# A change to a kernel

A Trainium2 kernel in raw Bass for eight cores. Each change is traced through the code before it is run; then its result is given, and at the end why.

## The inputs

The reference program's inputs, by name, type and shape, before any split over the cores:

~~~text
L0_attn_hidden_states: float32 [4, 2048, 2048]
L0_attn_Wq: float32 [2048, 2048]
L0_attn_bq: float32 [2048]
L0_attn_Wk: float32 [512, 2048]
L0_attn_bk: float32 [512]
L0_attn_Wv: float32 [512, 2048]
L0_attn_bv: float32 [512]
L0_attn_Wo: float32 [2048, 2048]
L0_ffn_down_w: float32 [2048, 1024]
L0_ffn_down_b: float32 [1024]
L0_ffn_up_w: float32 [1024, 2048]
L0_ffn_up_b: float32 [2048]
L0_ffn_router_w: float32 [2048, 8]
L0_ffn_router_b: float32 [8]
L0_ffn_shared_w1: float32 [1024, 1024]
L0_ffn_shared_b1: float32 [1024]
L0_ffn_shared_w2: float32 [1024, 1024]
L0_ffn_shared_b2: float32 [1024]
L0_ffn_core_w: float32 [2048, 2048]
L0_ffn_core_b: float32 [2048]
L0_ffn_e0_w1: float32 [1024, 1024]
L0_ffn_e0_b1: float32 [1024]
L0_ffn_e0_w2: float32 [1024, 1024]
L0_ffn_e0_b2: float32 [1024]
L0_ffn_e1_w1: float32 [1024, 2048]
L0_ffn_e1_b1: float32 [2048]
L0_ffn_e1_w2: float32 [2048, 1024]
L0_ffn_e1_b2: float32 [1024]
L0_ffn_e2_w1: float32 [1024, 3072]
L0_ffn_e2_b1: float32 [3072]
L0_ffn_e2_w2: float32 [3072, 1024]
L0_ffn_e2_b2: float32 [1024]
L0_ffn_e3_w1: float32 [1024, 4096]
L0_ffn_e3_b1: float32 [4096]
L0_ffn_e3_w2: float32 [4096, 1024]
L0_ffn_e3_b2: float32 [1024]
L0_ffn_e4_w1: float32 [1024, 1024]
L0_ffn_e4_b1: float32 [1024]
L0_ffn_e4_w2: float32 [1024, 1024]
L0_ffn_e4_b2: float32 [1024]
L0_ffn_e5_w1: float32 [1024, 2048]
L0_ffn_e5_b1: float32 [2048]
L0_ffn_e5_w2: float32 [2048, 1024]
L0_ffn_e5_b2: float32 [1024]
L0_ffn_e6_w1: float32 [1024, 3072]
L0_ffn_e6_b1: float32 [3072]
L0_ffn_e6_w2: float32 [3072, 1024]
L0_ffn_e6_b2: float32 [1024]
L0_ffn_e7_w1: float32 [1024, 4096]
L0_ffn_e7_b1: float32 [4096]
L0_ffn_e7_w2: float32 [4096, 1024]
L0_ffn_e7_b2: float32 [1024]
~~~

## The kernel

This version passes the check below.

~~~python
import numpy as np
import ml_dtypes
import concourse.bass as bass
import concourse.mybir as mybir
from concourse.bass_utils import run_bass_kernel_spmd
F32 = mybir.dt.float32
BF16 = mybir.dt.bfloat16
I32 = mybir.dt.int32
AF = mybir.ActivationFunctionType
ALU = mybir.AluOpType
AX = mybir.AxisListType
HID = 2048
T = 1024
L = 1024
NE = 8
HE = [1024, 2048, 3072, 4096, 1024, 2048, 3072, 4096]
NCH = [h // 128 for h in HE]
CH_BASE = np.cumsum([0] + NCH).tolist()
NCH_TOT = sum(NCH)
EPS_ATTN = 1e-6
EPS_LN = 1e-5
CAP = [448, 320, 256, 192, 448, 320, 256, 192]
STRIDE = 1032
GROUPS = [(e, g) for e in range(NE) for g in range(HE[e] // 1024)]
NG = len(GROUPS)
WQ0, WO0, DN0, SW1, CO0 = 2, 6, 10, 12, 13
EX0 = 17
SW2 = EX0 + 2 * NG
UP0 = SW2 + 1
NBLK = UP0 + 2
class Count:
    def __init__(self, handle):
        self.h = handle
        self.v = 0
class Lane:
    def __init__(self, count):
        self.count = count
        self.q = []
        self.seen = {}
    def after(self, *toks):
        for tok in toks:
            if tok is None:
                continue
            c, val = tok
            if self.seen.get(id(c), 0) >= val:
                continue
            self.seen[id(c)] = val
            self.q.append(lambda eng, h=c.h, val=val: eng.wait_ge(h, val))
    def do(self, fn, *toks):
        self.after(*toks)
        self.q.append(fn)
    def step(self, fn, *toks):
        self.after(*toks)
        c = self.count
        c.v += 1
        self.q.append(lambda eng, h=c.h: fn(eng).then_inc(h, 1))
        return (c, c.v)
    def dma(self, c, out, in_, *toks):
        self.after(*toks)
        c.v += 16
        self.q.append(lambda eng, h=c.h: eng.dma_start(out, in_).then_inc(h, 16))
        return (c, c.v)
    def branch(self, count):
        kept = (self.q, self.seen, self.count)
        self.q, self.seen, self.count = [], dict(self.seen), count
        return kept
    def join(self, kept, flag):
        body = self.q
        self.q, self.seen, self.count = kept
        def run_if(eng):
            reg = eng.value_load(flag)
            with eng.If(reg > 0):
                for it in body:
                    it(eng)
        self.q.append(run_if)
    def run(self, eng):
        for it in self.q:
            it(eng)
def build_nc():
    C = CAP
    nc = bass.Bass("TRN2", target_bir_lowering=False,
                   detect_race_conditions=False)
    def din(name, shape, dt=F32):
        return nc.dram_tensor(name, list(shape), dt, kind="ExternalInput")
    wts = din("wts", (NBLK, 4, 128, 2048))
    x4 = din("x4", (4, 4, 128, 2048))
    bq_t = din("bq_t", (128, 16))
    bk_b = din("bk_b", (128, 512))
    bv_b = din("bv_b", (128, 512))
    down_b_t = din("down_b_t", (128, 8))
    up_b_t = din("up_b_t", (128, 16))
    core_b_t = din("core_b_t", (128, 16))
    b1_t = din("b1_t", (128, NCH_TOT + 8))
    b2all = din("b2all", (9, L))
    rw32 = din("rw32", (128, 512))
    rb_b = din("rb_b", (128, 64))
    cst_f = din("cst_f", (128, 488))
    cst_h = din("cst_h", (128, 384), BF16)
    sel_h = din("sel_h", (48, 2048), BF16)
    out = nc.dram_tensor("out", [HID, T], F32, kind="ExternalOutput")
    xg = nc.dram_tensor("xg", [NE * STRIDE, L], BF16, kind="Internal")
    yd = nc.dram_tensor("yd", [NE * STRIDE, L], F32, kind="Internal")
    import contextlib
    stx = contextlib.ExitStack()
    def sb(name, shape, dt):
        return stx.enter_context(nc.sbuf_tensor(name, list(shape), dt))
    def cnt(name):
        return Count(stx.enter_context(nc.semaphore(name)))
    bank = [stx.enter_context(nc.psum_tensor(f"bk{i}", [128, 512], F32))
            for i in range(8)]
    bankh = [b.bitcast(BF16) for b in bank]
    rA = sb("rA", (128, 16384), F32)
    rB = sb("rB", (128, 8192), F32)
    rC = sb("rC", (128, 8192), F32)
    rD = sb("rD", (128, 4096), F32)
    rE = sb("rE", (128, 4096), F32)
    rS = sb("rS", (128, 4096), F32)
    ms = sb("ms", (128, 6144), F32)
    smx = sb("smx", (128, 528), F32)
    def hv(t):
        return t[:].bitcast(BF16)
    slot = {
        "A0": hv(rA)[:, 0:8192], "A1": hv(rA)[:, 8192:16384],
        "A2": hv(rA)[:, 16384:24576], "A3": hv(rA)[:, 24576:32768],
        "B0": hv(rB)[:, 0:8192], "B1": hv(rB)[:, 8192:16384],
        "C0": hv(rC)[:, 0:8192], "C1": hv(rC)[:, 8192:16384],
        "D": hv(rD), "E": hv(rE), "S": hv(rS),
    }
    cin = {k: [cnt(f"c{k}_{q}") for q in range(4)] for k in slot}
    bqs = sb("bqs", (128, 16), F32)
    dbs = sb("dbs", (128, 8), F32)
    ubs = sb("ubs", (128, 16), F32)
    cbs = sb("cbs", (128, 16), F32)
    bsum = sb("bsum", (128, 16), F32)
    b1s = sb("b1s", (128, NCH_TOT + 8), F32)
    rbb = sb("rbb", (128, 64), F32)
    cf = sb("cf", (128, 488), F32)
    ch = sb("ch", (128, 384), BF16)
    epsc = sb("epsc", (128, 1), F32)
    wc = sb("wc", (128, 256), BF16)
    gat = sb("gat", (128, 16), F32)
    slt = sb("slt", (128, 16), I32)
    flg = sb("flg", (128, 1), I32)
    matf = cf[:, 0:128]
    selr = cf[:, 128:136]
    w8c = cf[:, 136:200]
    nct = cf[:, 200:264]
    sbase = cf[:, 264:336]
    capc = cf[:, 336:344]
    wct = cf[:, 344:472]
    idb = ch[:, 0:128]
    trib = ch[:, 128:256]
    oneb = ch[:, 256:384]
    kvaug = hv(smx)[:, 0:520]
    ksel = hv(smx)[:, 520:776]
    rws = smx[:, 0:512]
    def msl(a, n=512):
        return ms[:, a:a + n]
    cPE, cAC, cDV, cPO = cnt("cPE"), cnt("cAC"), cnt("cDV"), cnt("cPO")
    c_ld = cnt("c_ld")
    c_zf = cnt("c_zf")
    c_sel = cnt("c_sel")
    c_rw = cnt("c_rw")
    c_xr = [cnt(f"c_xr{i}") for i in range(4)]
    c_sc = cnt("c_sc")
    c_lx = [cnt(f"c_lx{i}") for i in range(4)]
    c_ys = [cnt(f"c_ys{i}") for i in range(4)]
    c_ga = [cnt(f"c_ga{i}") for i in range(2)]
    c_rr = cnt("c_rr")
    c_out = cnt("c_out")
    pe, ac, dv, po, sp = Lane(cPE), Lane(cAC), Lane(cDV), Lane(cPO), Lane(None)
    def load(name, blk, *free):
        po.after(*free)
        return [po.dma(cin[name][q], slot[name][:, q * 2048:(q + 1) * 2048],
                       wts.ap()[blk, q]) for q in range(4)]
    bfree = [None] * 8
    def mm(o, lt, r, a, z, skip=False):
        return lambda e: e.matmul(o, lt, r, start=a, stop=z,
                                  skip_group_check=skip)
    def tp(o, i, idn):
        return lambda e: e.transpose(o, i, idn)
    def act(o, i, f, bias=None, scale=None):
        kw = {}
        if bias is not None:
            kw["bias"] = bias
        if scale is not None:
            kw["scale"] = scale
        return lambda e: e.activation(o, i, f, **kw)
    def tt(o, a, b, op):
        return lambda e: e.tensor_tensor(o, a, b, op)
    def ts(o, a, s1, s2, o1, o2=None):
        if o2 is None:
            return lambda e: e.tensor_scalar(o, a, s1, None, o1)
        return lambda e: e.tensor_scalar(o, a, s1, s2, o1, o2)
    def stt(o, a, s, b, o1, o2):
        return lambda e: e.scalar_tensor_tensor(o, a, s, b, o1, o2)
    def cp(o, i):
        return lambda e: e.tensor_copy(o, i)
    def mset(o, val):
        return lambda e: e.memset(o, val)
    wk, xb, wv = [], [[], [], [], []], []
    for q in range(4):
        cs = slice(q * 2048, (q + 1) * 2048)
        wk.append(po.dma(cin["D"][q], slot["D"][:, cs], wts.ap()[0, q]))
        xb[2].append(po.dma(cin["A2"][q], slot["A2"][:, cs], x4.ap()[2, q]))
        wv.append(po.dma(cin["E"][q], slot["E"][:, cs], wts.ap()[1, q]))
    for b in (3, 0, 1):
        for q in range(4):
            cs = slice(q * 2048, (q + 1) * 2048)
            xb[b].append(po.dma(cin[f"A{b}"][q], slot[f"A{b}"][:, cs],
                                x4.ap()[b, q]))
    bkb, bvb = msl(0), msl(512)
    for s_, d_ in [(bk_b, bkb), (bv_b, bvb), (bq_t, bqs[:]), (down_b_t, dbs[:]),
                   (up_b_t, ubs[:]), (core_b_t, cbs[:]), (b1_t, b1s[:]),
                   (rb_b, rbb[:]), (cst_f, cf[:]), (cst_h, ch[:])]:
        t_ld = sp.dma(c_ld, d_, s_.ap())
    sel = ms[0:48, 4096:5120].bitcast(BF16)
    t_sel = sp.dma(c_sel, sel, sel_h.ap())
    zy = rC[:, 0:1024]
    zt = hv(rC)[:, 0:1024]
    dv.do(mset(epsc[:, 0:1], EPS_LN))
    t_zm = dv.step(mset(zy, 0.0))
    for e in range(NE):
        for r0 in range(0, C[e], 128):
            t_zf = sp.dma(c_zf, xg.ap()[e * STRIDE + r0:e * STRIDE + r0 + 128, :],
                          zt, t_zm)
    skr = [hv(rB)[:, i * 512:(i + 1) * 512] for i in range(8)]
    vr = [hv(rB)[:, 4096 + i * 520:4096 + (i + 1) * 520] for i in range(8)]
    ones4d = hv(rB)[:, 4096:4096 + 8 * 520].rearrange(
        "p (s g c) -> p s g c", g=4, c=130)[:, :, :, 128:130]
    t_one = dv.step(mset(ones4d, 1.0))
    t1 = [msl(1024), msl(1536)]
    t2 = [msl(2048), msl(2560)]
    t3 = [msl(3072), msl(3584)]
    t_sk = [None] * 16
    t_kv = [None] * 16
    t3_tok = [None, None]
    t2_tok = [None, None]
    def kv_evict(s, kb, vb, tk, tv):
        i = s % 2
        ring_free = t_kv[s - 8] if s >= 8 else None
        dv.after(t_ld)
        a = dv.step(tt(t1[i], bank[kb][:], bkb, ALU.add), tk)
        bfree[kb] = a
        m = dv.step(ts(t2[i], t1[i], 0.0, None, ALU.min), a, t2_tok[i])
        x = ac.step(act(t3[i], t2[i], AF.Exp), m, t3_tok[i])
        t2_tok[i] = x
        vd = vr[s % 8].rearrange("p (g c) -> p g c", c=130)[:, :, 0:128]
        v = dv.step(tt(vd, bank[vb][:].rearrange("p (g c) -> p g c", c=128),
                       bvb.rearrange("p (g c) -> p g c", c=128), ALU.add),
                    tv, ring_free, t_one)
        bfree[vb] = v
        t_sk[s] = dv.step(stt(skr[s % 8], t1[i], 0.0, t3[i], ALU.max, ALU.add),
                          x)
        t3_tok[i] = t_sk[s]
    def kv_state(s):
        pe.after(t_sk[s])
        if s == 0:
            pe.after(bfree[6], bfree[7])
        for g in range(4):
            f = mm(bank[6 + g // 2][:, (g % 2) * 130:(g % 2) * 130 + 129],
                   skr[s % 8][:, g * 128:(g + 1) * 128],
                   vr[s % 8][:, g * 130:g * 130 + 129],
                   s == 0 and g % 2 == 0, s == 15, True)
            if g == 3:
                t_kv[s] = pe.step(f)
            else:
                pe.do(f)
    xs = lambda b, jc, s: slot[f"A{b}"][:, jc * 512 + s * 128:
                                        jc * 512 + s * 128 + 128]
    wkc = lambda jc: slot["D"][:, jc * 512:(jc + 1) * 512]
    wvc = lambda jc: slot["E"][:, jc * 512:(jc + 1) * 512]
    tks, tvs = [None] * 4, [None] * 4
    for q in range(4):
        for wsl, wt, b0, tt_ in ((wkc, wk, 0, tks), (wvc, wv, 4, tvs)):
            pe.after(wt[q], xb[2][q])
            for s in range(4):
                for jc in range(4 * q, 4 * q + 4):
                    f = mm(bank[b0 + s][:], xs(2, jc, s), wsl(jc),
                           jc == 0, jc == 15)
                    if jc == 15:
                        tt_[s] = pe.step(f)
                    else:
                        pe.do(f)
    t_x2done = tvs[3]
    for s in range(4):
        kv_evict(s, s, 4 + s, tks[s], tvs[s])
    kv_next = 0
    t_x3done = None
    for n, b in enumerate((3, 0, 1)):
        pe.after(*xb[b])
        for s4 in range(4):
            s = 4 + 4 * n + s4
            kb = 2 * (s % 3)
            toks = []
            for wsl, bi in ((wkc, kb), (wvc, kb + 1)):
                pe.after(bfree[bi])
                for jc in range(16):
                    f = mm(bank[bi][:], xs(b, jc, s4), wsl(jc), jc == 0, jc == 15)
                    if jc == 15:
                        toks.append(pe.step(f))
                    else:
                        pe.do(f)
            kv_evict(s, kb, kb + 1, toks[0], toks[1])
            while kv_next <= s - 3:
                kv_state(kv_next)
                kv_next += 1
            if s == 7:
                t_x3done = toks[1]
    t_kvw = toks[1]
    sp.after(t_x2done)
    for e in range(NE):
        for r0 in range(C[e], STRIDE, 128):
            m = min(128, STRIDE - r0)
            t_zf = sp.dma(c_zf, yd.ap()[e * STRIDE + r0:e * STRIDE + r0 + m, :],
                          zy[0:m, :])
    QS = ["S", "A2", "A3", "C1"]
    wq = [None] * 4
    wq[0] = load("S", WQ0)
    wq[3] = load("C1", WQ0 + 3)
    wq[1] = load("A2", WQ0 + 1, t_x2done)
    wq[2] = load("A3", WQ0 + 2, t_x3done)
    OS = ["D", "E", "S", "B0"]
    wo = [None] * 4
    wo[0] = load("D", WO0, t_kvw)
    wo[1] = load("E", WO0 + 1, t_kvw)
    sq = lambda th, h: slot[f"B{th}"][:, h * 512:(h + 1) * 512]
    at = lambda th, h: slot[f"C{th}"][:, h * 512:(h + 1) * 512]
    rdn = [ms[0:48, 5120:5376].bitcast(BF16), ms[0:48, 5376:5632].bitcast(BF16)]
    rcp = ms[0:16, 5632:6144]
    bcs = [msl(0), msl(512)]
    dv.do(mset(ms[0:48, 5120:5632], 0.0))
    t_sq = [[None] * 16, [None] * 16]
    t_rd = [None, None]
    t_bcs = [None, None]
    t_ksel = None
    def kv_finish():
        for g in range(4):
            c = dv.step(cp(kvaug[:, g * 130:g * 130 + 129],
                           bank[6 + g // 2][:, (g % 2) * 130:(g % 2) * 130 + 129]),
                        t_kv[15])
        z = dv.step(mset(ksel, 0.0))
        bfree[6] = bfree[7] = c
        dv.after(z, c)
        for h in range(16):
            g = h // 4
            k = dv.step(cp(ksel[:, 17 * h:17 * h + 1],
                           kvaug[:, g * 130 + 128:g * 130 + 129]))
        return k
    def den_mm(th, h):
        pe.after(t_sq[th][h], t_ksel)
        if h == 0:
            pe.after(bfree[6 + th])
        f = mm(bank[6 + th][0:16, :], ksel[:, h * 16:h * 16 + 16], sq(th, h),
               h == 0, h == 15)
        return pe.step(f)
    def rden(th, tok):
        a = dv.step(ts(rcp, bank[6 + th][0:16, :], EPS_ATTN, None, ALU.add), tok)
        bfree[6 + th] = a
        b = dv.step(lambda e: e.reciprocal(rcp, rcp), a)
        c = dv.step(cp(rdn[th][0:16, :], rcp), b)
        t_rd[th] = dv.step(tt(rdn[th][32:48, :], rcp, rdn[th][0:16, :],
                              ALU.subtract), c)
    def attn_head(th, h):
        b = pe.step(mm(bank[5][:], sel[:, h * 128:(h + 1) * 128], rdn[th],
                       True, True), t_rd[th], t_sel, bfree[5])
        n = pe.step(mm(bank[4][:], kvaug[:, (h // 4) * 130:(h // 4) * 130 + 128],
                       sq(th, h), True, True), bfree[4])
        c = ac.step(act(bcs[h % 2], bank[5][:], AF.Copy), b, t_bcs[h % 2])
        bfree[5] = c
        t = dv.step(tt(at(th, h), bank[4][:], bcs[h % 2], ALU.mult), n, c, t_zf,
                    q_last[3])
        bfree[4] = t_bcs[h % 2] = t
        return n, t
    t_at = [[None] * 16, [None] * 16]
    t1_tok = [None, None]
    q_last = [None] * 4
    nq = 0
    for th in range(2):
        for f_ in range(16):
            bi = nq % 3
            i = nq % 2
            blk = f_ // 4
            pe.after(bfree[bi], wq[blk][f_ % 4], *xb[th])
            for jc in range(16):
                f = mm(bank[bi][:],
                       slot[QS[blk]][:, (f_ % 4) * 2048 + jc * 128:
                                     (f_ % 4) * 2048 + jc * 128 + 128],
                       slot[f"A{th}"][:, jc * 512:(jc + 1) * 512],
                       jc == 0, jc == 15)
                if jc == 15:
                    tq = pe.step(f)
                else:
                    pe.do(f)
            if th == 1 and f_ % 4 == 3:
                q_last[blk] = tq
            if th == 0 and f_ == 0:
                while kv_next < 16:
                    kv_state(kv_next)
                    kv_next += 1
                t_ksel = kv_finish()
            r = ac.step(act(t1[i], bank[bi][:], AF.Relu, bias=bqs[:, f_:f_ + 1]),
                        tq, t1_tok[i], t3_tok[i])
            m = dv.step(ts(t2[i], bank[bi][:], bqs[:, f_:f_ + 1], 0.0, ALU.add,
                           ALU.min), r, t2_tok[i])
            bfree[bi] = m
            x = ac.step(act(t3[i], t2[i], AF.Exp), m, t3_tok[i])
            t2_tok[i] = x
            ring_free = t_kv[15]
            t_sq[th][f_] = dv.step(tt(sq(th, f_), t1[i], t3[i], ALU.add), x,
                                   ring_free)
            t1_tok[i] = t3_tok[i] = t_sq[th][f_]
            nq += 1
            if f_ >= 2:
                td = den_mm(th, f_ - 2)
            if th == 1 and f_ >= 1:
                t_at[0][f_ - 1] = attn_head(0, f_ - 1)
        if th == 0:
            pend = [14, 15]
            for h in pend:
                td = den_mm(0, h)
            rden(0, td)
    t_at[0][15] = attn_head(0, 15)
    for h in (14, 15):
        td = den_mm(1, h)
    rden(1, td)
    t_qdone = tq
    wo[2] = load("S", WO0 + 2, q_last[0])
    wo[3] = load("B0", WO0 + 3, t_at[0][15][0], t_kv[15])
    y1 = lambda th, oc: rA[:, th * 8192 + oc * 512:th * 8192 + oc * 512 + 512]
    x2b = lambda th, oc: slot[f"B{1 - th}"][:, oc * 512:(oc + 1) * 512]
    gx2 = lambda th, oc: slot[f"C{th}"][:, oc * 512:(oc + 1) * 512]
    xr = [[rA[:, 12288 + i * 512:12288 + (i + 1) * 512] for i in range(4)],
          [msl(1024 + i * 512) for i in range(4)]]
    S1 = [rA[:, 14336:14848], msl(4096)]
    S2 = [rA[:, 14848:15360], msl(4608)]
    sqt = [msl(3072), msl(3584)]
    mean, rstd = msl(0), msl(512)
    tmp = [msl(5120), msl(5632)]
    t_sqt = [t3_tok[0], t3_tok[1]]
    t_xr = [None] * 4
    t_stat = [None, None]
    t_x2 = [[None] * 16, [None] * 16]
    t_x2b = [[None] * 16, [None] * 16]
    t_gx2 = [[None] * 16, [None] * 16]
    t_tmp = [None, None]
    t_mr = None
    wo_done = [[None] * 4, [None] * 4]
    def ln_stats(s1, s2, toks, after_mean):
        a = pe.step(mm(bank[6][:], matf, s1, True, True), bfree[6], *toks)
        b = pe.step(mm(bank[7][:], matf, s2, True, True), bfree[7])
        c = dv.step(cp(mean, bank[6][:]), a, after_mean)
        d = dv.step(tt(rstd, mean, mean, ALU.mult), c)
        e = dv.step(tt(rstd, bank[7][:], rstd, ALU.subtract), b, d)
        bfree[6], bfree[7] = c, e
        f = ac.step(act(rstd, rstd, AF.Sqrt, bias=epsc[:, 0:1]), e)
        return dv.step(lambda en: en.reciprocal(rstd, rstd), f), b
    def ln1_tile(th, oc):
        i = oc % 2
        a = dv.step(tt(tmp[i], y1(th, oc), mean, ALU.subtract), t_stat[th],
                    t_tmp[i])
        b = dv.step(tt(y1(th, oc), tmp[i], rstd, ALU.mult), a)
        t_tmp[i] = b
        t_x2[th][oc] = b
        t_x2b[th][oc] = ac.step(act(x2b(th, oc), y1(th, oc), AF.Copy), b,
                                wo_done[1][3] if th == 1 else t_at[1][15][0])
        t_gx2[th][oc] = ac.step(act(gx2(th, oc), y1(th, oc), AF.Gelu),
                                wo_done[th][3])
    nw = 0
    ys2 = [None, None]
    for th in range(2):
        for oc in range(16):
            bi = nw % 3
            blk = oc // 4
            i = oc % 2
            rb = oc % 4
            xtok = sp.dma(c_xr[rb], xr[th][rb],
                          x4.ap()[th, oc // 4, :, (oc % 4) * 512:(oc % 4) * 512 + 512],
                          t_xr[rb], q_last[2] if th == 0 else None,
                          t1_tok[0], t1_tok[1], t2_tok[0], t2_tok[1])
            pe.after(bfree[bi], wo[blk][oc % 4])
            for fc in range(16):
                if oc == 0:
                    pe.after(t_at[th][fc][1])
                f = mm(bank[bi][:],
                       slot[OS[blk]][:, (oc % 4) * 2048 + fc * 128:
                                     (oc % 4) * 2048 + fc * 128 + 128],
                       at(th, fc), fc == 0, fc == 15)
                if fc == 15:
                    tw = pe.step(f)
                else:
                    pe.do(f)
            if oc % 4 == 3:
                wo_done[th][blk] = tw
            ty = dv.step(tt(y1(th, oc), bank[bi][:], xr[th][rb], ALU.add), tw, xtok)
            bfree[bi] = t_xr[rb] = ty
            tq2 = ac.step(act(sqt[i], y1(th, oc), AF.Square), ty, t_sqt[i])
            if oc == 0:
                q0 = tq2
            elif oc == 1:
                s1t = dv.step(tt(S1[th], y1(th, 0), y1(th, 1), ALU.add), ty)
                s2t = dv.step(tt(S2[th], sqt[0], sqt[1], ALU.add), q0, tq2)
                t_sqt = [s2t, s2t]
            else:
                s1t = dv.step(tt(S1[th], S1[th], y1(th, oc), ALU.add), ty, s1t)
                s2t = dv.step(tt(S2[th], S2[th], sqt[i], ALU.add), tq2, s2t)
                t_sqt[i] = s2t
            nw += 1
            if th == 0:
                t_at[1][oc] = attn_head(1, oc)
            elif oc == 0:
                t_stat[0], _ = ln_stats(S1[0], S2[0], ys2[0], t_at[1][15][1])
            else:
                ln1_tile(0, oc - 1)
        ys2[th] = (s1t, s2t)
    ln1_tile(0, 15)
    dn = [load("D", DN0, wo_done[1][0]), load("E", DN0 + 1, wo_done[1][1])]
    t_rw = sp.dma(c_rw, rws, rw32.ap(), t_at[1][15][0])
    lgt = [msl(1024), msl(1536)]
    t_lg = [None, None]
    t_lgm = [None] * 8
    def router(th):
        pe.after(bfree[5], t_rw)
        for jc in range(16):
            q = jc % 4
            f = mm(bank[5][32 * q:32 * q + 32, :], rws[:, jc * 32:(jc + 1) * 32],
                   y1(th, jc), jc < 4, jc >= 12)
            pe.after(t_x2[th][jc])
            tr = pe.step(f)
        t_lg[th] = dv.step(cp(lgt[th], bank[5][:]), tr)
        bfree[5] = t_lg[th]
    def logits(th):
        if th == 0:
            pe.after(bfree[4])
        for k in range(4):
            ti = 4 * th + k
            t_lgm[ti] = pe.step(mm(bank[4][:, ti * 8:(ti + 1) * 8],
                                   lgt[th][:, k * 128:(k + 1) * 128], selr,
                                   ti == 0, ti == 7, True), t_lg[th])
    gT = lambda th, lc: slot["S"][:, th * 4096 + lc * 512:
                                  th * 4096 + (lc + 1) * 512]
    t_gT = [[None] * 8, [None] * 8]
    dn_last = [None, None]
    nd = 0
    def down_tile(th, lc):
        nonlocal nd
        bi = nd % 3
        blk = lc // 4
        pe.after(bfree[bi], dn[blk][lc % 4])
        for jc in range(16):
            pe.after(t_x2b[th][jc])
            f = mm(bank[bi][:],
                   slot["DE"[blk]][:, (lc % 4) * 2048 + jc * 128:
                                   (lc % 4) * 2048 + jc * 128 + 128],
                   x2b(th, jc), jc == 0, jc == 15)
            if jc == 15:
                td = pe.step(f)
            else:
                pe.do(f)
        dn_last[blk] = td
        t_gT[th][lc] = ac.step(act(gT(th, lc), bank[bi][:], AF.Gelu,
                                   bias=dbs[:, lc:lc + 1]), td,
                               wo_done[1][2])
        bfree[bi] = t_gT[th][lc]
        nd += 1
        return td
    grow = lambda ti: hv(ms)[:, ti * 1024:(ti + 1) * 1024]
    t_gr = [None] * 8
    def grow_tile(ti):
        th, k = ti // 4, ti % 4
        bi = 6 + ti % 2
        pe.after(bfree[bi])
        for lc in range(8):
            t = pe.step(tp(bankh[bi][:, lc * 128:(lc + 1) * 128],
                           gT(th, lc)[:, k * 128:(k + 1) * 128], idb),
                        t_gT[th][lc])
        t_gr[ti] = dv.step(cp(grow(ti), bankh[bi][:]), t, t_lgm[7],
                           t_tmp[0], t_tmp[1])
        bfree[bi] = t_gr[ti]
    router(0)
    for lc in range(2):
        down_tile(0, lc)
    t_stat[1], _ = ln_stats(S1[1], S2[1], ys2[1], t_tmp[1])
    for oc in range(16):
        ln1_tile(1, oc)
    logits(0)
    for lc in range(2, 8):
        t_d0 = down_tile(0, lc)
    router(1)
    sw1 = load("B1", SW1, t_d0)
    down_tile(1, 4)
    logits(1)
    for lc in (5, 6, 7):
        down_tile(1, lc)
    co = [None] * 4
    co[0] = load("E", CO0, dn_last[1])
    def r3(a):
        return a.rearrange("p (t e) -> p t e", e=8)
    def rt(i):
        return ms[:, 5120 + i * 64:5184 + i * 64]
    def bc(a):
        return a.unsqueeze(2).to_broadcast((128, 8, 8))
    lg, e1, mk1, lg2, mk2, wk_, pr, Mf = [rt(i) for i in range(8)]
    sl = ms[:, 5632:5704]
    m1 = ms[:, 5704:5712]
    m2 = ms[:, 5712:5720]
    mx = ms[:, 5720:5728]
    sm = ms[:, 5728:5736]
    p1 = ms[:, 5736:5744]
    t_e = ms[:, 5744:5752]
    sf = ms[:, 5752:5768]
    ov = ms[:, 5768:5776]
    ovm = ms[:, 5776:5777]
    M9 = ms[:, 5780:5816].bitcast(BF16)
    cM = ms[:, 5816:5852].bitcast(BF16)
    cMf = ms[:, 5860:5932]
    def d1(fn, *toks):
        nonlocal t_r
        t_r = dv.step(fn, t_r, *toks)
        return t_r
    t_r = None
    def red(o, a, op):
        return lambda e: e.tensor_reduce(o, r3(a), AX.X, op)
    def routing():
        nonlocal t_r
        d1(tt(lg, bank[4][:, 0:64], rbb[:], ALU.add), t_lgm[7], t_tmp[0], t_tmp[1])
        bfree[4] = t_r
        d1(tt(lg, lg, nct, ALU.add))
        d1(red(m1, lg, ALU.max))
        d1(tt(r3(e1), r3(lg), bc(m1), ALU.is_ge))
        d1(tt(wk_, e1, w8c, ALU.mult))
        d1(red(mx, wk_, ALU.max))
        d1(tt(r3(mk1), r3(wk_), bc(mx), ALU.is_equal))
        d1(stt(lg2, mk1, -1e30, lg, ALU.mult, ALU.add))
        d1(red(m2, lg2, ALU.max))
        d1(tt(r3(e1), r3(lg2), bc(m2), ALU.is_ge))
        d1(tt(wk_, e1, w8c, ALU.mult))
        d1(red(mx, wk_, ALU.max))
        d1(tt(r3(mk2), r3(wk_), bc(mx), ALU.is_equal))
        d1(tt(r3(pr), r3(lg), bc(m1), ALU.subtract))
        x = ac.step(act(pr, pr, AF.Exp), t_r)
        a = dv.step(tt(t_e, m2, m1, ALU.subtract))
        x2 = ac.step(act(t_e, t_e, AF.Exp), a)
        d1(tt(Mf, mk1, mk2, ALU.add))
        d1(mset(cMf, 0.0))
        for t in range(1, 9):
            d1(tt(cMf[:, t * 8:t * 8 + 8], cMf[:, t * 8 - 8:t * 8],
                  Mf[:, t * 8 - 8:t * 8], ALU.add))
        d1(cp(cM, cMf))
        d1(mset(M9, 0.0))
        tm = d1(cp(M9[:, 0:64], Mf))
        pe.do(mm(bank[3][:, 0:72], oneb, cM, True, False), tm, bfree[3])
        tr = pe.step(mm(bank[3][:, 0:72], trib, M9, False, True))
        d1(red(sm, pr, ALU.add), x)
        d1(lambda e: e.reciprocal(sm, sm))
        d1(tt(p1, t_e, sm, ALU.mult), x2)
        d1(tt(p1, p1, sm, ALU.subtract))
        x3 = ac.step(act(t_e, p1, AF.Exp), t_r)
        d1(tt(sl, bank[3][:, 0:72], sbase, ALU.add), tr)
        d1(tt(ov, bank[3][:, 64:72], capc, ALU.subtract))
        bfree[3] = t_r
        d1(tt(wk_, mk1, sl[:, 0:64], ALU.mult))
        d1(red(sf[:, 0:8], wk_, ALU.add))
        d1(tt(wk_, mk2, sl[:, 0:64], ALU.mult))
        d1(red(sf[:, 8:16], wk_, ALU.add))
        t_sl = d1(cp(slt[:], sf))
        d1(lambda e: e.tensor_reduce(ovm, ov, AX.X, ALU.max))
        d1(ts(ovm, ovm, 0.0, None, ALU.max))
        t_fl = d1(cp(flg[:], ovm))
        d1(ts(sm, t_e, 1.0, None, ALU.add), x3)
        d1(lambda e: e.reciprocal(sm, sm))
        g0 = gat[:, 0:8]
        g1 = gat[:, 8:16]
        d1(ts(g0, sm, 10.0, None, ALU.mult))
        d1(tt(g1, g0, t_e, ALU.mult))
        d1(tt(r3(e1), r3(mk1), bc(g0), ALU.mult))
        d1(tt(r3(wk_), r3(mk2), bc(g1), ALU.mult))
        d1(tt(e1, e1, wk_, ALU.add))
        wc3 = wc[:].rearrange("p (t k) -> p t k", k=32)
        d1(cp(wc3[:, :, 8:24], wct.rearrange("p (t k) -> p t k", k=16)))
        t_wc = d1(ts(wc3[:, :, 0:8], r3(e1), -1.0, 10.0, ALU.mult, ALU.add))
        return t_sl, t_fl, t_wc
    for ti in range(4):
        grow_tile(ti)
    t_sl, t_fl, t_wc = routing()
    for lc in range(4):
        t_d1 = down_tile(1, lc)
    co[1] = load("D", CO0 + 1, dn_last[0])
    Us = lambda th, hc: slot["B0"][:, th * 4096 + hc * 512:
                                   th * 4096 + (hc + 1) * 512]
    t_Us = [[None] * 8, [None] * 8]
    nsh = 0
    for hc in range(8):
        for th in range(2):
            bi = nsh % 3
            pe.after(bfree[bi], sw1[hc // 2])
            for lc in range(8):
                f = mm(bank[bi][:],
                       slot["B1"][:, (hc // 2) * 2048 + lc * 256 + (hc % 2) * 128:
                                  (hc // 2) * 2048 + lc * 256 + (hc % 2) * 128 + 128],
                       gT(th, lc), lc == 0, lc == 7)
                pe.after(t_gT[th][lc])
                if lc == 7:
                    tz = pe.step(f)
                else:
                    pe.do(f)
            t_Us[th][hc] = ac.step(act(Us(th, hc), bank[bi][:], AF.Gelu,
                                       bias=b1s[:, NCH_TOT + hc:NCH_TOT + hc + 1]),
                                   tz, t_d1)
            bfree[bi] = t_Us[th][hc]
            nsh += 1
        if hc in (1, 3, 5, 7):
            grow_tile(4 + hc // 2)
    t_sh1 = tz
    for ti in range(8):
        for k in range(2):
            po.after(t_gr[ti], t_sl, t_zf)
            c_sc.v += 16
            def scat(e, ti=ti, k=k):
                return e.indirect_dma_start(
                    xg.ap(), bass.IndirectOffsetOnAxis(
                        ap=slt[:, k * 8 + ti:k * 8 + ti + 1], axis=0),
                    grow(ti), None).then_inc(c_sc.h, 16)
            po.do(scat)
    t_sc = (c_sc, c_sc.v)
    CS = ["E", "D", "B1", "E"]
    co[2] = load("B1", CO0 + 2, t_sh1)
    t_yc = [[None] * 16, [None] * 16]
    co_last = [None] * 4
    nco = 0
    for oc in range(16):
        blk = oc // 4
        for th in range(2):
            bi = nco % 3
            pe.after(bfree[bi], co[blk][oc % 4])
            for jc in range(16):
                pe.after(t_gx2[th][jc])
                f = mm(bank[bi][:],
                       slot[CS[blk]][:, (oc % 4) * 2048 + jc * 128:
                                     (oc % 4) * 2048 + jc * 128 + 128],
                       gx2(th, jc), jc == 0, jc == 15)
                if jc == 15:
                    tc = pe.step(f)
                else:
                    pe.do(f)
            t_yc[th][oc] = dv.step(tt(y1(th, oc), y1(th, oc), bank[bi][:],
                                      ALU.add), tc, t_x2b[th][oc], t_gx2[th][oc])
            bfree[bi] = t_yc[th][oc]
            nco += 1
        if oc % 4 == 3:
            co_last[blk] = tc
        if oc == 3:
            co[3] = load("E", CO0 + 3, co_last[0])
    RING = ["B1", "E", "C0", "C1"]
    ring_free = [co_last[2], co_last[3], co_last[3], co_last[3]]
    order = [(0, 0)]
    for g in range(1, NG):
        order += [(g, 0), (g - 1, 1)]
    order.append((NG - 1, 1))
    wex = {}
    npos = 0
    def next_load(blk):
        nonlocal npos
        s = npos % 4
        npos += 1
        return s, load(RING[s], blk, ring_free[s])
    landing = [hv(ms)[:, 8192 + i * 1024:8192 + (i + 1) * 1024] for i in range(4)]
    Yacc = [msl(i * 1024, 1024) for i in range(4)]
    XgT = lambda b, lc, n: slot["S"][:, b * 4096 + lc * 512:b * 4096 + lc * 512 + n]
    Ub = lambda b, hc, a, n: slot["D"][:, b * 4096 + hc * 512 + a:
                                       b * 4096 + hc * 512 + a + n]
    def tiles(e):
        return [(r0, min(128, C[e] - r0)) for r0 in range(0, C[e], 128)]
    nland = 0
    t_land = [t_r, t_r, t_r, t_r]
    land_of = {}
    def xg_load(e):
        nonlocal nland
        for r0, m in tiles(e):
            i = nland % 4
            nland += 1
            tok = sp.dma(c_lx[i], landing[i][0:m, :],
                         xg.ap()[e * STRIDE + r0:e * STRIDE + r0 + m, :],
                         t_sc, t_land[i])
            land_of[(e, r0)] = (i, tok)
            t_land[i] = None
            xg_tr_plan.setdefault(e, []).append((r0, m, i, tok))
    xg_tr_plan = {}
    xgt_free = [t_sh1, t_sh1]
    t_xgt = {}
    ntr = 0
    def xg_transpose(e, last_gr):
        nonlocal ntr
        b = e % 2
        toks = []
        for r0, m, i, tok in xg_tr_plan[e]:
            bi = 6 + ntr % 2
            ntr += 1
            pe.after(bfree[bi], tok)
            for lc in range(8):
                t = pe.step(tp(bankh[bi][:, lc * 128:lc * 128 + m],
                               landing[i][0:m, lc * 128:(lc + 1) * 128],
                               idb[0:m, 0:m]))
            t_land[i] = t
            dst = slot["S"][:, b * 4096:(b + 1) * 4096].rearrange(
                "p (l n) -> p l n", n=512)[:, :, r0:r0 + m]
            src = bankh[bi].rearrange("p (l n) -> p l n", n=128)[:, :, 0:m]
            c = dv.step(cp(dst, src), t, xgt_free[b], *last_gr)
            bfree[bi] = c
            toks.append(c)
        t_xgt[e] = toks
    u_free = [co_last[1], co_last[1]]
    t_U = {}
    nz = 0
    nm = 0
    def gemm1(gi):
        nonlocal nz
        e, g = GROUPS[gi]
        s, ck = wex[(gi, 0)]
        for hc in range(8):
            bi = nz % 3
            nz += 1
            pe.after(bfree[bi], ck[hc // 2], *t_xgt[e])
            for lc in range(8):
                a = (hc // 2) * 2048 + lc * 256 + (hc % 2) * 128
                f = mm(bank[bi][:, 0:C[e]], slot[RING[s]][:, a:a + 128],
                       XgT(e % 2, lc, C[e]), lc == 0, lc == 7)
                if lc == 7:
                    tz = pe.step(f)
                else:
                    pe.do(f)
            col = CH_BASE[e] + g * 8 + hc
            t_U[(gi, hc)] = ac.step(act(Ub(gi % 2, hc, 0, C[e]),
                                        bank[bi][:, 0:C[e]], AF.Gelu,
                                        bias=b1s[:, col:col + 1]),
                                    tz, u_free[gi % 2])
            bfree[bi] = t_U[(gi, hc)]
        ring_free[s] = tz
        if g == HE[e] // 1024 - 1:
            xgt_free[e % 2] = tz
    t_ydma = [t_sc, t_sc, t_sc, t_sc]
    ytile = {}
    ny = 0
    t_y = {}
    def gemm2(gi):
        nonlocal nm, ny
        e, g = GROUPS[gi]
        last = g == HE[e] // 1024 - 1
        s, ck = wex[(gi, 1)]
        if g == 0:
            for r0, m in tiles(e):
                ytile[(e, r0)] = ny % 4
                ny += 1
        for lh in range(2):
            for r0, m in tiles(e):
                bi = 3 + nm % 3
                nm += 1
                yb = ytile[(e, r0)]
                pe.after(bfree[bi], ck[2 * lh], ck[2 * lh + 1])
                for hc in range(8):
                    a = (2 * lh + hc // 4) * 2048 + (hc % 4) * 512
                    pe.after(t_U[(gi, hc)])
                    f = mm(bank[bi][0:m, :], Ub(gi % 2, hc, r0, m),
                           slot[RING[s]][:, a:a + 512], hc == 0, hc == 7)
                    if hc == 7:
                        tm = pe.step(f)
                    else:
                        pe.do(f)
                dst = Yacc[yb][0:m, lh * 512:(lh + 1) * 512]
                if g == 0:
                    t = dv.step(cp(dst, bank[bi][0:m, :]), tm, t_ydma[yb])
                else:
                    t = dv.step(tt(dst, dst, bank[bi][0:m, :], ALU.add), tm,
                                t_y[(yb, lh)])
                bfree[bi] = t
                t_y[(yb, lh)] = t
        ring_free[s] = tm
        u_free[gi % 2] = tm
        return last
    def y_store(e):
        for r0, m in tiles(e):
            yb = ytile[(e, r0)]
            t_ydma[yb] = sp.dma(c_ys[yb],
                                yd.ap()[e * STRIDE + r0:e * STRIDE + r0 + m, :],
                                Yacc[yb][0:m, :], t_y[(yb, 0)], t_y[(yb, 1)])
    xg_load(0)
    xg_transpose(0, ())
    xg_load(1)
    for idx, (gi, kind) in enumerate(order):
        blk = EX0 + 2 * gi + kind
        wex[(gi, kind)] = next_load(blk)
        e, g = GROUPS[gi]
        ng = HE[e] // 1024
        if kind == 0:
            gemm1(gi)
            if g == ng - 1 and e + 1 < NE:
                xg_transpose(e + 1, ())
                if e + 2 < NE:
                    xg_load(e + 2)
        else:
            if gemm2(gi):
                y_store(e)
    t_lastmm = u_free[(NG - 1) % 2]
    sw2s, sw2 = next_load(SW2)
    up0s, up0 = next_load(UP0)
    up1s, up1 = next_load(UP0 + 1)
    t_yall = list(t_ydma)
    fPE, fAC, fDV = cnt("fPE"), cnt("fAC"), cnt("fDV")
    f_w = [cnt(f"f_w{q}") for q in range(4)]
    f_x = [cnt(f"f_x{i}") for i in range(4)]
    f_y = [cnt(f"f_y{i}") for i in range(4)]
    for ln in (pe, ac, dv, po, sp):
        ln.after(t_fl, t_zf)
    kept = [ln.branch(c) for ln, c in ((pe, fPE), (ac, fAC), (dv, fDV),
                                       (po, None), (sp, None))]
    def beyond():
        fb = list(bfree)
        w_free = t_lastmm
        xt_free = None
        uf = None
        yf = list(t_yall)
        lf = list(t_land)
        nzz = 0
        def fload(blk):
            po.after(w_free)
            return [po.dma(f_w[q], slot["C1"][:, q * 2048:(q + 1) * 2048],
                           wts.ap()[blk, q]) for q in range(4)]
        for e in range(NE):
            for c0 in range(C[e], STRIDE, 512):
                n = min(512, STRIDE - c0)
                tl = [(r, min(128, n - r)) for r in range(0, n, 128)]
                xt = []
                for i, (r, m) in enumerate(tl):
                    row = e * STRIDE + c0 + r
                    tok = sp.dma(f_x[i], landing[i][0:m, :],
                                 xg.ap()[row:row + m, :], lf[i])
                    bi = 6 + i % 2
                    pe.after(fb[bi], tok)
                    for lc in range(8):
                        t = pe.step(tp(bankh[bi][:, lc * 128:lc * 128 + m],
                                       landing[i][0:m, lc * 128:(lc + 1) * 128],
                                       idb[0:m, 0:m]))
                    lf[i] = t
                    dst = slot["S"][:, 0:4096].rearrange(
                        "p (l n) -> p l n", n=512)[:, :, r:r + m]
                    src = bankh[bi].rearrange("p (l n) -> p l n", n=128)[:, :, 0:m]
                    fb[bi] = dv.step(cp(dst, src), t, xt_free, t_lastmm)
                    xt.append(fb[bi])
                ya = {}
                for g in range(HE[e] // 1024):
                    gi = GROUPS.index((e, g))
                    ck = fload(EX0 + 2 * gi)
                    us = []
                    for hc in range(8):
                        bi = nzz % 3
                        nzz += 1
                        pe.after(fb[bi], ck[hc // 2], *xt)
                        for lc in range(8):
                            a = (hc // 2) * 2048 + lc * 256 + (hc % 2) * 128
                            f = mm(bank[bi][:, 0:n], slot["C1"][:, a:a + 128],
                                   XgT(0, lc, n), lc == 0, lc == 7)
                            if lc == 7:
                                w_free = pe.step(f)
                            else:
                                pe.do(f)
                        col = CH_BASE[e] + g * 8 + hc
                        u = ac.step(act(Ub(0, hc, 0, n), bank[bi][:, 0:n], AF.Gelu,
                                        bias=b1s[:, col:col + 1]), w_free, uf,
                                    t_lastmm)
                        fb[bi] = u
                        us.append(u)
                    xt_free = w_free
                    ck = fload(EX0 + 2 * gi + 1)
                    for lh in range(2):
                        for i, (r, m) in enumerate(tl):
                            bi = 3 + nzz % 3
                            nzz += 1
                            pe.after(fb[bi], ck[2 * lh], ck[2 * lh + 1], *us)
                            for hc in range(8):
                                a = (2 * lh + hc // 4) * 2048 + (hc % 4) * 512
                                f = mm(bank[bi][0:m, :], Ub(0, hc, r, m),
                                       slot["C1"][:, a:a + 512], hc == 0, hc == 7)
                                if hc == 7:
                                    w_free = pe.step(f)
                                else:
                                    pe.do(f)
                            dst = Yacc[i][0:m, lh * 512:(lh + 1) * 512]
                            if g == 0:
                                t = dv.step(cp(dst, bank[bi][0:m, :]), w_free, yf[i])
                            else:
                                t = dv.step(tt(dst, dst, bank[bi][0:m, :], ALU.add),
                                            w_free, ya[(i, lh)])
                            fb[bi] = t
                            ya[(i, lh)] = t
                    uf = w_free
                for i, (r, m) in enumerate(tl):
                    row = e * STRIDE + c0 + r
                    yf[i] = sp.dma(f_y[i], yd.ap()[row:row + m, :],
                                   Yacc[i][0:m, :], ya[(i, 0)], ya[(i, 1)])
        for ln in (pe, dv, po, ac):
            ln.after(*yf)
            ln.after(*[t for t in fb if t is not None and t[0] in (fDV, fAC)])
    beyond()
    for ln, k in zip((pe, ac, dv, po, sp), kept):
        ln.join(k, flg[0:1, 0:1])
    Rr = slot["C1"][:, 0:1024]
    coef = slot["C1"][0:17, 1024:2048]
    gb = [[rS[:, i * 2048:i * 2048 + 1024], rS[:, i * 2048 + 1024:i * 2048 + 2048]]
          for i in range(2)]
    t_R1 = po.dma(c_rr, Rr[8:17, :], b2all.ap(), t_lastmm)
    phr = yd.ap().rearrange("(e s) l -> e s l", s=STRIDE)[:, 0, :]
    po.after(*t_yall)
    t_R = po.dma(c_rr, Rr[0:8, :], phr)
    pe.after(t_wc, bfree[7])
    for ti in range(8):
        t = pe.step(tp(bankh[7][0:32, ti * 128:(ti + 1) * 128],
                       wc[:, ti * 32:(ti + 1) * 32], idb))
    t_co = dv.step(cp(coef, bankh[7][0:17, :]), t, t_lastmm)
    bfree[7] = t_co
    accb = [hv(ms)[:, 8192 + i * 1024:8192 + (i + 1) * 1024] for i in range(4)]
    t_acc = [None] * 8
    gb_free = [xgt_free[0], xgt_free[0]]
    accb_free = [t_land[i] for i in range(4)]
    def combine(ti):
        b = ti % 2
        po.after(gb_free[b], xgt_free[1], *t_yall)
        for k in range(2):
            c_ga[b].v += 16
            def gath(e, k=k):
                return e.indirect_dma_start(
                    gb[b][k], None, yd.ap(), bass.IndirectOffsetOnAxis(
                        ap=slt[:, k * 8 + ti:k * 8 + ti + 1], axis=0)
                ).then_inc(c_ga[b].h, 16)
            po.do(gath)
        tg = (c_ga[b], c_ga[b].v)
        a = ac.step(act(gb[b][0], gb[b][0], AF.Copy, scale=gat[:, ti:ti + 1]), tg)
        t_acc[ti] = dv.step(stt(accb[ti % 4], gb[b][1], gat[:, 8 + ti:9 + ti],
                                gb[b][0], ALU.mult, ALU.add), a, tg,
                            accb_free[ti % 4])
        gb_free[b] = t_acc[ti]
    moeT = lambda th, lc: slot["D"][:, th * 4096 + lc * 512:
                                    th * 4096 + (lc + 1) * 512]
    t_mo = [[None] * 8, [None] * 8]
    for ti in range(4):
        combine(ti)
    for th in range(2):
        for lc in range(8):
            pe.after(bfree[lc], sw2[lc // 2])
            for hc in range(8):
                a = (lc // 2) * 2048 + hc * 256 + (lc % 2) * 128
                pe.do(mm(bank[lc][:], slot[RING[sw2s]][:, a:a + 128], Us(th, hc),
                         hc == 0, False), t_Us[th][hc])
        pe.after(t_R, t_R1, t_co)
        for lc in range(8):
            pe.do(mm(bank[lc][:], Rr[0:17, lc * 128:(lc + 1) * 128],
                     coef[:, th * 512:(th + 1) * 512], False, False))
        for k in range(4):
            ti = 4 * th + k
            pe.after(t_acc[ti])
            for lc in range(8):
                f = mm(bank[lc][:, k * 128:(k + 1) * 128],
                       accb[k][:, lc * 128:(lc + 1) * 128], idb, False, k == 3)
                if k < 3 and lc < 7:
                    pe.do(f)
                    continue
                t = pe.step(f)
                if lc == 7:
                    accb_free[k] = t
                if k == 3:
                    if lc % 2 == 0:
                        bfree[lc] = ac.step(act(moeT(th, lc), bank[lc][:], AF.Copy,
                                                scale=0.1), t, t_lastmm)
                    else:
                        bfree[lc] = dv.step(ts(moeT(th, lc), bank[lc][:], 0.1, None,
                                               ALU.mult), t, t_lastmm)
                    t_mo[th][lc] = bfree[lc]
        if th == 0:
            for ti in range(4, 8):
                combine(ti)
    t_sh2 = t
    S1 = [msl(0), msl(512)]
    S2 = [msl(1024), msl(1536)]
    sqt = [msl(2048), msl(2560)]
    mean, rstd = msl(3072), msl(3584)
    tmp4 = [rB[:, i * 512:(i + 1) * 512] for i in range(8)]
    t_bs = dv.step(tt(bsum[:], ubs[:], cbs[:], ALU.add))
    t_sqt = [None, None]
    t_tm = [t_sh2] * 8
    ls = [None, None]
    t_stat = [None, None]
    def ln2_tile(th, oc):
        i = (th * 16 + oc) % 8
        a = po.step(tt(tmp4[i], y1(th, oc), mean, ALU.subtract), t_stat[th], t_tm[i])
        b = dv.step(tt(y1(th, oc), tmp4[i], rstd, ALU.mult), a)
        t_tm[i] = b
        sp.dma(c_out, out.ap()[oc * 128:(oc + 1) * 128, th * 512:(th + 1) * 512],
               y1(th, oc), b)
        return b
    ups = [(up0s, up0), (up1s, up1)]
    nu = 0
    dv.after(*t_yall)
    ac.after(*t_yall)
    po.after(*t_yall)
    for th in range(2):
        for oc in range(16):
            bi = nu % 5
            i = oc % 2
            s, ck = ups[oc // 8]
            pe.after(bfree[bi], ck[(oc % 8) // 2])
            for lc in range(8):
                a = ((oc % 8) // 2) * 2048 + lc * 256 + (oc % 2) * 128
                f = mm(bank[bi][:], slot[RING[s]][:, a:a + 128], moeT(th, lc),
                       lc == 0, lc == 7)
                pe.after(t_mo[th][lc])
                if lc == 7:
                    tu = pe.step(f)
                else:
                    pe.do(f)
            ty = dv.step(stt(y1(th, oc), bank[bi][:], bsum[:, oc:oc + 1],
                             y1(th, oc), ALU.add, ALU.add), tu, t_bs, t_yc[th][oc])
            bfree[bi] = ty
            tq2 = ac.step(act(sqt[i], y1(th, oc), AF.Square), ty, t_sqt[i])
            if oc == 0:
                q0 = tq2
            elif oc == 1:
                s1t = dv.step(tt(S1[th], y1(th, 0), y1(th, 1), ALU.add), ty)
                s2t = po.step(tt(S2[th], sqt[0], sqt[1], ALU.add), q0, tq2)
                t_sqt = [s2t, s2t]
            else:
                s1t = dv.step(tt(S1[th], S1[th], y1(th, oc), ALU.add), ty, s1t)
                s2t = po.step(tt(S2[th], S2[th], sqt[i], ALU.add), tq2, s2t)
                t_sqt[i] = s2t
            nu += 1
            if th == 1:
                if oc == 0:
                    t_stat[0], _ = ln_stats(S1[0], S2[0], ls[0], None)
                else:
                    tl_ = ln2_tile(0, oc - 1)
        ls[th] = (s1t, s2t)
    tl_ = ln2_tile(0, 15)
    t_stat[1], _ = ln_stats(S1[1], S2[1], ls[1], tl_)
    for oc in range(16):
        ln2_tile(1, oc)
    sp.after((c_out, c_out.v))
    with nc.Block("all") as blk:
        @blk.tensor
        def _(e):
            pe.run(e)
        @blk.scalar
        def _(e):
            ac.run(e)
        @blk.vector
        def _(e):
            dv.run(e)
        @blk.gpsimd
        def _(e):
            po.run(e)
        @blk.sync
        def _(e):
            sp.run(e)
    stx.close()
    nc.finalize()
    return nc
def _cols(m, k0, k, c0, n, cc):
    a = m[k0:k0 + k, c0:c0 + n].reshape(k // 128, 128, n // cc, cc)
    return a.transpose(2, 1, 0, 3).reshape(4, 128, 2048)
def _stage_weights(inp):
    f = np.ascontiguousarray
    g = lambda n: inp["L0_ffn_" + n]
    w = np.empty((NBLK, 4, 128, 2048), np.float32)
    for i, n in enumerate(("Wk", "Wv")):
        a = inp["L0_attn_" + n].T.reshape(4, 4, 128, 512)
        w[i] = a.transpose(0, 2, 1, 3).reshape(4, 128, 2048)
    wq, wo = inp["L0_attn_Wq"].T, inp["L0_attn_Wo"].T
    for i in range(4):
        w[WQ0 + i] = _cols(wq, 0, 2048, i * 512, 512, 128)
        w[WO0 + i] = _cols(wo, 0, 2048, i * 512, 512, 128)
        w[CO0 + i] = _cols(g("core_w"), 0, 2048, i * 512, 512, 128)
    for i in range(2):
        w[DN0 + i] = _cols(g("down_w"), 0, 2048, i * 512, 512, 128)
        w[UP0 + i] = _cols(g("up_w"), 0, 1024, i * 1024, 1024, 256)
    w[SW1] = _cols(g("shared_w1"), 0, 1024, 0, 1024, 256)
    w[SW2] = _cols(g("shared_w2"), 0, 1024, 0, 1024, 256)
    for i, (e, gr) in enumerate(GROUPS):
        w[EX0 + 2 * i] = _cols(g(f"e{e}_w1"), 0, 1024, gr * 1024, 1024, 256)
        a = g(f"e{e}_w2")[gr * 1024:(gr + 1) * 1024].reshape(2, 4, 128, 2, 512)
        w[EX0 + 2 * i + 1] = a.transpose(3, 0, 2, 1, 4).reshape(4, 128, 2048)
    m = {"wts": w}
    col = lambda a: f(a.reshape(-1, 128).T)
    m["bq_t"] = col(inp["L0_attn_bq"])
    m["bk_b"] = f(np.broadcast_to(inp["L0_attn_bk"], (128, 512)))
    m["bv_b"] = f(np.broadcast_to(inp["L0_attn_bv"], (128, 512)))
    m["down_b_t"] = col(g("down_b"))
    m["up_b_t"] = col(g("up_b"))
    m["core_b_t"] = col(g("core_b"))
    m["b1_t"] = f(np.concatenate([col(g(f"e{e}_b1")) for e in range(NE)]
                                 + [col(g("shared_b1"))], axis=1))
    m["b2all"] = f(np.stack([g(f"e{e}_b2") for e in range(NE)] + [g("shared_b2")]))
    rw = np.zeros((128, 16, 32), np.float32)
    rw[:, :, 0:8] = g("router_w").reshape(16, 128, 8).transpose(1, 0, 2)
    m["rw32"] = rw.reshape(128, 512)
    m["rb_b"] = f(np.broadcast_to(np.tile(g("router_b"), 8), (128, 64)))
    cost = np.array([2 * 1024 * h for h in HE], np.float32) * np.float32(1e-7)
    cf = np.zeros((128, 488), np.float32)
    cf[:, 0:128] = 1.0 / 2048
    for q in range(4):
        for e in range(8):
            cf[32 * q + e, 128 + e] = 1.0
    cf[:, 136:200] = np.tile(8.0 - np.arange(8), 8)
    cf[:, 200:264] = np.tile(-cost, 8)
    cf[:, 264:336] = np.tile(np.arange(8) * STRIDE + 1.0, 9)
    cf[:, 336:344] = np.array(CAP) - 1.0
    cf[:, 344:472] = np.tile(np.r_[np.full(8, 10.0), 1.0, np.zeros(7)], 8)
    m["cst_f"] = cf
    h = np.zeros((128, 384), np.float32)
    h[:, 0:128] = np.eye(128)
    h[:, 128:256] = np.triu(np.ones((128, 128)), 1)
    h[:, 256:384] = 1.0
    m["cst_h"] = h.astype(ml_dtypes.bfloat16)
    s = np.zeros((48, 16, 128), np.float32)
    for i in range(16):
        s[i, i, :] = 1.0
        s[32 + i, i, :] = 1.0
    m["sel_h"] = s.reshape(48, 2048).astype(ml_dtypes.bfloat16)
    return m
def kernel(**inputs):
    x = np.asarray(inputs["L0_attn_hidden_states"], dtype=np.float32)
    wmap = _stage_weights({k: np.asarray(v, dtype=np.float32)
                           for k, v in inputs.items()
                           if k != "L0_attn_hidden_states"})
    nc = build_nc()
    in_maps = []
    for c in range(8):
        b, half = c // 2, c % 2
        xt = x[b].T.reshape(4, 4, 128, 4, 512).transpose(3, 0, 2, 1, 4)
        if half:
            xt = xt[[2, 3, 0, 1]]
        im = dict(wmap)
        im["x4"] = np.ascontiguousarray(xt).reshape(4, 4, 128, 2048)
        in_maps.append(im)
    res = run_bass_kernel_spmd(nc, in_maps, core_ids=list(range(8)))
    y = np.empty((4, 2048, 2048), dtype=np.float32)
    for c in range(8):
        b, half = c // 2, c % 2
        y[b, half * 1024:(half + 1) * 1024, :] = res.results[c]["out"].T
    return y
~~~

## The check

Each version is built for the chip and then run in the instruction-level simulator with its race detector on. The run must end, and the outputs must be finite and agree with the reference within bounds. A version can fail by a data race, a semaphore race, a deadlock, NaN or inf, wrong values, a read of memory that it has not written, or a refusal by the build. The simulator fills memory that was never written with NaN and refuses most reads of bytes that still belong to an earlier tile.

## Change 1, to the kernel above

~~~diff
--- before.py
+++ after.py
@@ -222,8 +222,9 @@
     t_zm = dv.step(mset(zy, 0.0))
     for e in range(NE):
         for r0 in range(0, C[e], 128):
-            t_zf = sp.dma(c_zf, xg.ap()[e * STRIDE + r0:e * STRIDE + r0 + 128, :],
-                          zt, t_zm)
+            m = min(128, C[e] - r0)
+            t_zf = sp.dma(c_zf, xg.ap()[e * STRIDE + r0:e * STRIDE + r0 + m, :],
+                          zt[0:m, :], t_zm)
     skr = [hv(rB)[:, i * 512:(i + 1) * 512] for i in range(8)]
     vr = [hv(rB)[:, 4096 + i * 520:4096 + (i + 1) * 520] for i in range(8)]
     ones4d = hv(rB)[:, 4096:4096 + 8 * 520].rearrange(
@@ -314,6 +315,8 @@
             m = min(128, STRIDE - r0)
             t_zf = sp.dma(c_zf, yd.ap()[e * STRIDE + r0:e * STRIDE + r0 + m, :],
                           zy[0:m, :])
+            t_zf = sp.dma(c_zf, xg.ap()[e * STRIDE + r0:e * STRIDE + r0 + m, :],
+                          zt[0:m, :])
     QS = ["S", "A2", "A3", "C1"]
     wq = [None] * 4
     wq[0] = load("S", WQ0)
~~~

### Trace

1. The hunks, in order.
 - Hunk 1: the first zero-fill loop computes `m = min(128, C[e] - r0)` and stores `zt[0:m, :]` into `m` rows of `xg`. Semaphore `c_zf`, queue SP.
 - Hunk 2: in the later loop over `range(C[e], STRIDE, 128)`, a second SP DMA on `c_zf` follows each `yd` store. It copies `zt[0:m, :]` to the same row numbers of `xg`, and `t_zf` becomes its token.

2. First loop by hand. For C=448, r0 = 0, 128, 256, 384 give m = 128, 128, 128, 64, covering rows 0..447 instead of 0..511. C=320 ends with m=64 at r0=256. C=256 has two full tiles. C=192 ends with m=64. The count is 4+3+2+2 = 11 per half, so 22 DMAs, as before. Source and destination are both [m, 1024] BF16, so there is no cast on the SP queue.

3. Does anyone read a row that has just lost its zero? `xg_load` uses `tiles(e)`, whose last tile is `min(128, C[e] - r0)`, so it reads exactly rows 0..C-1. Those remain filled. Row 0 of each expert, the phantom row used by `phr`, is still zero because `sbase` starts at `STRIDE*e + 1`.

4. Second loop by hand. For e=0, r0 runs 448, 576, 704, 832, 960; the last m = 72, ending at 1032. For C=320 there are six trips, the last 72 rows from 960. For C=256, seven trips, the last at 1024 with m=8. For C=192, seven trips, the last at 960 with m=72. For e=7 the last row is 7*1032+1031 = 8255, and `xg` has 8256 rows. Nothing runs out of bounds, and the ranges join the first loop's without overlap, so no two zero fills write one row.

5. Is `zt` still zero when the second loop reads it? `zt` is BF16 columns 0..1023 of `rC`, the first 2 KiB per partition; `zy` is fp32 columns 0..1023, 4 KiB, and contains it. `t_zm` follows `mset(zy, 0.0)`, and the SP lane already waited for it in the first loop. The next writers of `rC` matter. `load("C1", WQ0 + 3)` writes BF16 columns from 8192, far away. The first writer in C0 is `at(0, 0)` in `attn_head`, with `t_zf` among its tokens. That name is looked up when `attn_head` is called, after both loops, so it is the final token.

6. Does the final token cover every DMA? Total increments are 22 + 2*50 = 122 DMAs, where 50 is 2*(5+6+7+7). The value is 122*16 = 1952, formerly 72*16 = 1152. The full sum can be reached only when every one has landed, which avoids the hazard of DMAs sharing a semaphore that the Trainium skill's DMA page describes: only intermediate values are ambiguous, and none is waited on. The Trainium skill's DMA page does not give a ceiling for a semaphore value; the existing `f_w` lanes reach 20*2*2*16 = 1280, and nothing printed sets a bound near 1952.

7. Could a scatter race with a new zero fill? A token past capacity is scattered to a row up to e*STRIDE+1024, which hunk 2 now writes. The GpSimd lane runs `po.after(t_gr[ti], t_sl, t_zf)` before each `scat`, with the 1952 token, so the zeros have landed before any scattered row goes out. DMA order on a queue is not relied on.

8. Reads of the new rows occur in `beyond`, at rows from C[e]. SP passes `ln.after(t_fl, t_zf)` before the branch, and `xg_load` has already made SP wait for `t_sc`. Both writers are ordered before the read. Rows past the last scattered token now hold zero where they were unwritten, so the transposes there see defined data. Gathered results take only assigned slots, so values do not change.

9. Could the added waits close a cycle? SP waits for `t_x2done`, a PE step of the first projection, needing only the `wk`, `wv` and `xb[2]` loads issued by GpSimd. No new DMA waits on anything further. The vector engine waits for 1952 at `at(0, 0)`, and SP issues those DMAs without needing that engine again before then. The following `xr` DMAs come after on SP and merely start later.

10. Names: `m` at function level is assigned before each use, and `kv_evict` has its own `m`. DMA access is evaluated inside `dma` with `out` and `in_` bound as arguments, so late binding does not matter. No tensor grows.

11. Weighing: no fault stands. The riskiest new access is the `zt` read in the second loop against the attention write into C0, closed by `t_zf` in `attn_head`; next is the scatter into freshly zeroed overflow rows, closed by `po.after(t_gr[ti], t_sl, t_zf)`. The forecast is a pass.

Verdict before the run: it passes the check (chance of passing: 95 in 100).

### Result

The version passed the check. It also gave the right result on a Trainium2 chip.

## Why change 1 passed

A near version failed with a data race:

~~~text
RaceCondition: Single-core race (core 0)
WRITE(xg) without proper synchronization with prior op WRITE(xg) that updates c_zf to 64, but this WRITE only waited on c_zf >= 0. Both are SDMA packets (numbered per (queue, engine) ring, over the whole run, in the order their producers registered them): prior is packets on HWDGE queue of SP (qSPDynamicHW) engines 0,1,2,3,4,5,6,7,8,9,10,11,12,13,14,15 (#14 on engine 0); current is packets on HWDGE queue of SP (qSPDynamicHW) engines 0,1,2,3,4,5,6,7,8,9,10,11,12,13,14,15 (#34 on engine 0): the two DMAs spray these bytes over their engines differently (or the simulator does not know which engine [cut]
[cut]
~~~

From that version to this one:

~~~diff
--- before.py
+++ after.py
@@ -223,6 +223,7 @@
     for e in range(NE):
         for r0 in range(0, C[e], 128):
-            t_zf = sp.dma(c_zf, xg.ap()[e * STRIDE + r0:e * STRIDE + r0 + 128, :],
-                          zt, t_zm)
+            m = min(128, C[e] - r0)
+            t_zf = sp.dma(c_zf, xg.ap()[e * STRIDE + r0:e * STRIDE + r0 + m, :],
+                          zt[0:m, :], t_zm)
     skr = [hv(rB)[:, i * 512:(i + 1) * 512] for i in range(8)]
     vr = [hv(rB)[:, 4096 + i * 520:4096 + (i + 1) * 520] for i in range(8)]
~~~

The place most easily broken is the seam at row `C[e]` of `xg`. The first loop and the new store in the second loop both run on SP, and neither waits for the other's `c_zf` increments. `m = min(128, C[e] - r0)` with `zt[0:m, :]` keeps them on disjoint rows: for C=448 the first loop ends at row 447 and the second starts at 448.

The near version lacks exactly those lines. Its fourth fill of expert 0 wrote rows 384 to 511, and that DMA takes `c_zf` to 4*16 = 64. The second loop's first `xg` store covers rows 448 to 575, so 448 to 511 are written twice. The message names those two writes, says the later one waited only on `c_zf >= 0`, and says that the DMAs may spray the bytes over engines differently. The Trainium skill's DMA page agrees: placing two DMAs on one queue does not order them.

Later uses are closed by the final token, 122*16 = 1952. `attn_head` takes `t_zf` before the columns of `rC` that hold `zt` are overwritten, and `po.after(t_gr[ti], t_sl, t_zf)` holds back the scatters. Both writers put zeros in the overlap, so the near version's race would likely leave the right bytes on a chip; not run.

The trace in hindsight. Step 4 decided it: the two ranges "join the first loop's without overlap". It did not mark this as the riskiest point; step 11 ranked the `zt` read first, although the near version shows the seam is where this edit fails. The recounts hold: 22 first-loop DMAs, 50 trips of the second loop, 122 DMAs and 1952 against 1152 before, `f_w` at 1280, last row 8255 of 8256. Step 6 left the semaphore's ceiling open; the passing run and the chip run show that 1952 is reached without trouble.

To carry over. When a fill of a DRAM buffer is split between two loops of DMAs on one queue with no wait between them, check that the last partial tile of the first loop stops where the second begins, even if both write the same value.
